# A change to a kernel

A Trainium2 kernel in raw Bass for eight cores. Each change is traced through the code before it is run; then its result is given, and at the end why.

## The inputs

From the reference program:

~~~python
kernel_name = 'mk_perceiver_d1_seqx_r2_bfb7d6'
~~~

The reference program's inputs, by name, type and shape, before any split over the cores:

~~~text
x: float32 [16, 64, 512]
ctx_768: float32 [16, 512, 384]
L0_xattn_Wq: float32 [512, 512]
L0_xattn_bq: float32 [512]
L0_xattn_Wk: float32 [384, 512]
L0_xattn_bk: float32 [512]
L0_xattn_Wv: float32 [384, 512]
L0_xattn_bv: float32 [512]
L0_xattn_Wo: float32 [512, 512]
L0_xattn_bo: float32 [512]
L0_attn_w_qkv: float32 [512, 3072]
L0_attn_w_out: float32 [1024, 512]
L0_attn_b_out: float32 [512]
L0_attn_ln_gamma: float32 [512]
L0_attn_ln_beta: float32 [512]
L0_ffn_W_fc: float32 [2048, 512]
L0_ffn_b_fc: float32 [2048]
L0_ffn_A_fc: float32 [16, 512]
L0_ffn_B_fc: float32 [2048, 16]
L0_ffn_W_proj: float32 [512, 2048]
L0_ffn_b_proj: float32 [512]
L0_ffn_A_proj: float32 [16, 2048]
L0_ffn_B_proj: float32 [512, 16]
~~~

## The kernel

This version passes the check below. Parts that the changes do not touch are left out, as marked.

~~~python
from contextlib import ExitStack
import numpy as np
import concourse.bass as bass
from concourse import mybir
from concourse.alu_op_type import AluOpType as ALU
ACT = mybir.ActivationFunctionType
F32 = mybir.dt.float32
F32R = mybir.dt.float32r
I32 = mybir.dt.int32
X, XY = mybir.AxisListType.X, mybir.AxisListType.XY
CORES = 8
P = 128
DMA = 16
BANK = 512
SBUF_FROM, SBUF_TO = 16512, 229144
B, Q, S, D, C = 2, 64, 512, 512, 384
TOK = B * Q
DC, CC, SC = D // P, C // P, S // P
HEADS, LHEADS, DH = 16, 32, 32
PAIRS = HEADS // 2
INNER = LHEADS * DH
G = INNER // P
F = 2048
FT = F // P
R = 16
LR = 32
SCALE = DH ** -0.5
CLAMP = 10000.0
REST = 1792
RESTS = 14
RING = 6
BY_VECTOR = (0, 6, 10)
VW = DH + 1
BY_SCALAR = 10
NANS = B * PAIRS + RESTS - len(BY_VECTOR)
QMAX = 127.0
MAGIC = 1.5 * 2.0 ** 23
LORA = 2.0
NORM_EPS = (1e-5, 1e-5, 1e-6, 1e-5)
PIECES = (4, 5, 0, 1, 2, 3)
class Arena:
    def __init__(self, nc, at, to):
        self.nc, self.at, self.to = nc, at, to
    def place(self, name, shape, dtype=F32):
        size = 4 * int(np.prod(shape[1:]))
        t = self.nc.alloc_sbuf_tensor_at(name, shape, dtype, offset=self.at)
        self.last = self.at
        self.at += -(-size // 32) * 32
        assert self.at <= self.to, (name, self.at, self.to)
        return t
    def over(self, name, shape, dtype):
        return self.nc.alloc_sbuf_tensor_at(name, shape, dtype, offset=self.last)
def perceiver(nc, a, out):
    with ExitStack() as st:
        def sem(name):
            return st.enter_context(nc.semaphore(name))
        pairs = [st.enter_context(nc.psum_tensor(f"banks{i}", [P, 2, BANK], F32)) for i in range(4)]
        keep = Arena(nc, SBUF_FROM, SBUF_TO)
        place = keep.place
# ... lines 60 to 67 left out
        bq, bk, bv = (col_biases[:, i, :] for i in range(3))
# ... lines 69 to 114 left out
        early = Arena(nc, ffw_at, keep.at)
        wkh, wk_raw = early.place("wkh", [P, CC, D], F32R), early.place("wk_raw", [P, CC, D])
        wkl = early.over("wkl", [P, CC, D], F32R)
        cth, ctl, ctx_raw = [], [], []
        for b in range(B):
            cth.append(early.place(f"cth{b}", [P, CC, S], F32R))
            ctx_raw.append(early.place(f"ctx_raw{b}", [P, CC, S]))
            ctl.append(early.over(f"ctl{b}", [P, CC, S], F32R))
        wvh, wvl = early.place("wvh", [P, CC, D], F32R), early.place("wvl", [P, CC, D], F32R)
        keys = [None, early.place("keys1", [P, PAIRS, S], F32R)]
        uniform_rows = early.place("uniform_rows", [2 * B, D])
        work_at = keep.at
        work_to = SBUF_TO
        cross = Arena(nc, work_at, work_to)
        keys[0] = cross.place("keys0", [P, PAIRS, S], F32R)
        vals = [cross.place(f"vals{b}", [P, SC, HEADS, VW]) for b in range(B)]
        qT = cross.place("qT", [P, DC, TOK])
        at = cross.over("at", [P, DC, B, Q], F32)
        q_high, q_low = (cross.place(n, [P, PAIRS, B, 2 * Q], F32R) for n in ("q_high", "q_low"))
        probs = [cross.place(f"probs{i}", [P, S]) for i in range(2)]
        probsT = [cross.place(f"probsT{i}", [P, S]) for i in range(2)]
        wv_raw = cross.place("wv_raw", [P, CC, D])
        latent = Arena(nc, work_at, work_to)
        wout = latent.place("wout", [P, G, D])
        qkT = latent.place("qkT", [P, 2 * G, TOK])
# ... lines 140 to 145 left out
        U, S_ps, T_ps, O_ps = ([pair[:, i, :] for i in range(2)] for pair in pairs)
# ... lines 147 to 160 left out
        q_ready, bq_scaled, q_biased, q_is_high, q_spread = sem("q_ready"), sem("bq_scaled"), sem("q_biased"), sem("q_is_high"), sem("q_spread")
        unit_ready, k_high, k_low, v_ready = sem("unit_ready"), sem("k_high"), sem("k_low"), sem("v_ready")
        scores_ready, rawmax_ready, max_ready, exp_done, clamped = (sem(n) for n in ("scores_ready", "rawmax_ready", "max_ready", "exp_done", "clamped"))
        turned, pv_ready, sum_inverted, out_taken = (sem(n) for n in ("turned", "pv_ready", "sum_inverted", "out_taken"))
        copied_by_dve, copied_by_act = sem("copied_by_dve"), sem("copied_by_act")
        nan_step, nan_summed = sem("nan_step"), sem("nan_summed")
        uniform_summed, uniform_copied, uniform_turned, uniform_ready, outs_turned, at_biased, at_ready = (sem(n) for n in ("uniform_summed", "uniform_copied", "uniform_turned", "uniform_ready", "outs_turned", "at_biased", "at_ready"))
# ... lines 168 to 176 left out
        u_ready, u_step, u_packed, u_summed = (sem(n) for n in ("u_ready", "u_step", "u_packed", "u_summed"))
        xT_is_high, xT_is_low = sem("xT_is_high"), sem("xT_is_low")
        h_ready, gelu_done, h_turned, h_is_high, h_is_low = (sem(n) for n in ("h_ready", "gelu_done", "h_turned", "h_is_high", "h_is_low"))
        hscale_ready, unscale_ready, unscale_turned = sem("hscale_ready"), sem("unscale_ready"), sem("unscale_turned")
        half_out, z_ready, o_ready = sem("half_out"), sem("z_ready"), sem("o_ready")
        block = st.enter_context(nc.Block())
        UNITS = [(kind, b, u) for b in range(B) for kind in ("keys", "values") for u in range(DC)]
        BESIDE = {0: [6], 1: [7], **{n: [n + 6] for n in range(2, 10)}}
        SEEN_BESIDE_BY_ACT = {1: (2,), 2: (3,), 3: (4,), 4: (5,), 6: (8,), 7: (9,), 8: (12,), 9: (13,)}
        SEEN_BESIDE_BY_DVE = {0: 0, 6: 6, 8: 10}
        WK_PARTS = slice(0, P), slice(P, 2 * P), slice(2 * P, D)
        def own(e):
            return slice(64 * e, 64 * e + 64)
        def unit_bank(w):
            return (U + S_ps)[w] if w < DC else U[w % 2]
        def used_up(w):
            kind, b, u = UNITS[w]
            return (k_low, 2 * (4 * b + u + 1)) if kind == "keys" else (v_ready, 4 * b + u + 1)
        def seen(i):
            pairs_before = sum(i >= v for v in BY_VECTOR)
            if any(i in (v, v + 1) for v in BY_VECTOR):
                return seen_by_dve, pairs_before
            return seen_by_act, i + 1 - 2 * pairs_before
        def turned_copied(n):
            return (copied_by_dve, n + 1) if n < BY_SCALAR else (copied_by_act, n + 1 - BY_SCALAR)
        def output_half(i):
            return slice((1 - i) * D // 2, (2 - i) * D // 2)
        def by_chunk(ap):
            return ap.rearrange("p (c n) -> p c n", c=4)
        def turned_norm(half):
            return norm_banks[half][:, 0:2 * P].rearrange("p (c n) -> p c n", c=2)
        def latent_values(k, b, e):
            to = lvals[b][64 * e:64 * e + 64, 8 * k:8 * k + 8, e, :]
            return to, S_ps[k][64 * b:64 * b + 64, :].rearrange("p (j e d) -> p j e d", j=8, e=2)[:, :, e, :]
        def all_maxima(w):
            return (S_ps[1], S_ps[0])[w][:, 0:P]
        def octet(o):
            return lprobs[:, 4 * (o // 2):4 * (o // 2) + 4, 2 * (o % 2):2 * (o % 2) + 2, :]
        def queries(r):
            return qT[32 * r:32 * r + 32].rearrange("p c (b q) -> p c b q", b=B)
        def placed_queries(t, r, at_rows):
            by_half = t[32 * at_rows:32 * at_rows + 32].rearrange("p (c i) b n -> p c i b n", i=2)
            return by_half[:, :, r // 2, :, (r % 2) * Q:(r % 2 + 1) * Q]
        def high_queries(r, at_rows):
            return placed_queries(q_high, r, at_rows)
        def low_queries(r):
            return placed_queries(q_low, r, r)
        @block.sync
        def _(sp):
            sp.dma_start(wk_raw[:, :, WK_PARTS[0]], a["wk"][:, :, WK_PARTS[0]]).then_inc(wk_loaded[0], DMA)
            for c in range(CC):
                sp.dma_start(ctx_raw[0][:, c, :], a["ctx"][:, 0, c, :]).then_inc(ctx0_loaded[c], DMA)
            for i in (1, 2):
                sp.dma_start(wk_raw[:, :, WK_PARTS[i]], a["wk"][:, :, WK_PARTS[i]]).then_inc(wk_loaded[i], DMA)
            sp.dma_start(resid[:], a["x"]).then_inc(x_loaded, DMA)
            sp.dma_start(col_biases[:], a["col_biases"]).then_inc(cols_loaded, DMA)
            sp.dma_start(wv_raw[:], a["wv"]).then_inc(wv_loaded, DMA)
            sp.dma_start(wq[:], a["wq"]).then_inc(wq_loaded, DMA)
            sp.dma_start(ctx_raw[1][:], a["ctx"][:, 1]).then_inc(ctx1_loaded, DMA)
            for i in range(RESTS):
                if i >= RING:
                    sp.wait_ge(*seen(i - RING))
                sp.dma_start(rest[(i + 2) % RING][:], a["rest"][:, i * REST:(i + 1) * REST]).then_inc(rest_loaded[(i + 2) % RING], DMA)
                if i == 8:
                    sp.dma_start(wo[:], a["wo"]).then_inc(wo_loaded, DMA)
                    sp.dma_start(bo_rows[:], a["bo"].partition_broadcast(P)).then_inc(bo_loaded, DMA)
            for piece, last in zip(PIECES, (9, 9, 11, 12, 13, 13)):
                sp.wait_ge(*seen(last))
                if last > 10:
                    sp.wait_ge(*seen(11))
                sp.dma_start(wqkv[:, piece], a["wqkv"][:, piece]).then_inc(wqkv_loaded[piece], DMA)
            sp.wait_ge(q_ready, 1)
            sp.dma_start(bout_row[:], a["b_out"].unsqueeze(0)).then_inc(rows_loaded, DMA)
            for n, t in (("gamma", gamma_rows), ("beta", beta_rows), ("b_proj", bproj_rows)):
                sp.dma_start(t[:], a[n].partition_broadcast(P)).then_inc(rows_loaded, DMA)
            sp.dma_start(aT_raw[:], a["aT"]).then_inc(lora_loaded, DMA)
            sp.wait_ge(unit_ready, len(UNITS))
            for i in range(4):
                sp.dma_start(wfc_raw[:, i, :], a["wfc"][:, i, :]).then_inc(wfc_loaded[i], DMA)
            sp.wait_ge(scores_ready, B * PAIRS)
            sp.dma_start(wout[:], a["wout"]).then_inc(wout_loaded, DMA)
            sp.wait_ge(piece_ready, 2)
            sp.dma_start(bfc_raw[:], a["b_fc"]).then_inc(bfc_loaded, DMA)
            for i in range(4):
                sp.dma_start(wpj_raw[:, 4 * i:4 * i + 4, 0:D], a["wpj"][:, 4 * i:4 * i + 4, :]).then_inc(wpj_loaded[i], DMA)
            sp.wait_ge(piece_ready, 6)
            sp.dma_start(bpj_raw[:], a["b_pj"]).then_inc(bpj_loaded, DMA)
            for i in range(2):
                sp.wait_ge(o_ready, i + 1)
                cols = output_half(i)
                sp.dma_start(out[:, cols], o_rows[:, cols]).then_inc(stored, DMA)
            sp.wait_ge(stored, 2 * DMA)
        @block.gpsimd
        def _(pool):
            pool.memset(ident[:], 0.0).then_inc(ident_ready, 1)
            pool.wait_ge(ident_ready, 1)
            pool.affine_select(out=ident[:], in_=ident[:], compare_op=ALU.not_equal, fill=1.0, base=0,
                               pattern=[[-1, P]], channel_multiplier=1).then_inc(ident_ready, 1)
            pool.memset(q_high[:].bitcast(F32), 0.0).then_inc(consts_set, 1)
            pool.memset(q_low[:].bitcast(F32), 0.0).then_inc(consts_set, 1)
            pool.memset(power[:], -0.5).then_inc(consts_set, 1)
            pool.memset(lowest[:], -CLAMP).then_inc(consts_set, 1)
            for b in range(B):
                pool.memset(vals[b][:, :, :, DH:VW], 1.0).then_inc(consts_set, 1)
            pool.wait_ge(consts_set, 6)
            def invert_deviation(k):
                pool.wait_ge(eps_added, k + 1)
                pool.tensor_tensor(rstd[:], variance[:], power[:], ALU.pow).then_inc(rstd_ready, 1)
            invert_deviation(0)
            pool.wait_ge(bo_loaded, DMA)
            pool.wait_ge(xn_ready, 2)
            pool.tensor_tensor(resid[:], resid[:], bo_rows[:], ALU.add).then_inc(x_biased, 1)
            invert_deviation(1)
            pool.wait_ge(xn_ready, 4)
            pool.wait_ge(pv_ready, B * PAIRS)
            for b in range(B):
                pool.memset(lvals[b][:], 0.0).then_inc(lvals_zeroed, 1)
            pool.wait_ge(rows_loaded, 4 * DMA)
            pool.tensor_tensor(resid[:], resid[:], beta_rows[:], ALU.add).then_inc(beta_added, 1)
            def lnormalise(o):
                pool.wait_ge(lsum_inverted, o + 1)
                pool.tensor_tensor(octet(o), octet(o), rowsum[o % 2][:].unsqueeze(3).to_broadcast((P, 4, 2, Q)), ALU.mult).then_inc(lnormed, 1)
            def fc_whole(i):
                pool.wait_ge(fc_rounded, i + 1)
                pool.tensor_scalar(wfc[:, i, :], wfc_raw[:, i, :], -MAGIC, 1.0, ALU.add, ALU.mult).then_inc(fc_ready, 1)
            lnormalise(0)
            lnormalise(1)
            fc_whole(0)
            lnormalise(2)
            lnormalise(3)
            fc_whole(1)
            fc_whole(2)
            invert_deviation(2)
            invert_deviation(3)
            pool.wait_ge(xn_ready, 6)
            pool.tensor_tensor(resid[:], resid[:], bproj_rows[:], ALU.add).then_inc(beta_added, 1)
            pool.wait_ge(beta_added, 2)
            pool.wait_ge(bpj_high, 1)
            rows = slice(2 * LR, 3 * LR)
            pool.tensor_tensor(b_pj[rows], bpj_raw[rows], b_pj[rows].bitcast(F32), ALU.subtract).then_inc(bpj_low, 1)
        @block.scalar
        def _(act):
            def see_rest(i):
                k = seen(i)[1]
                act.wait_ge(rest_loaded[(i + 2) % RING], (i // RING + 1) * DMA)
                act.activation(rest[(i + 2) % RING][:], rest[(i + 2) % RING][:], ACT.Copy, scale=0.0,
                               accum_out=nansum[:, B * PAIRS + k - 1:B * PAIRS + k]).then_inc(seen_by_act, 1)
            def unit(w):
                kind, b, u = UNITS[w]
                act.wait_ge(unit_ready, w + 1)
                if kind == "keys":
                    for e in range(2):
                        act.activation(keys[b][own(e), 2 * u + e, :], unit_bank(w)[own(e), :], ACT.Identity, bias=bk[own(e), u:u + 1]).then_inc(k_high, 1)
                else:
                    act.copy(vals[b][:, u, :, 0:DH], unit_bank(w)[:].rearrange("p (h d) -> p h d", h=HEADS)).then_inc(v_ready, 1)
            def take_norm(k):
                for half in range(2):
                    act.wait_ge(xn_turned, 2 * k + half + 1)
                    act.copy(xnT[:, 2 * half:2 * half + 2, :], turned_norm(half)).then_inc(xnT_ready, 1)
            def exponentials(n):
                act.wait_ge(max_ready, n + 1)
                if n >= 2:
                    act.wait_ge(turned, n - 1)
                act.activation(bounds[n % 2][:], lowest[:], ACT.Exp, bias=negmax[n % 2][:])
                act.activation(probs[n % 2][:], S_ps[n % 2][:], ACT.Exp, bias=negmax[n % 2][:],
                               accum_out=nansum[:, n:n + 1]).then_inc(exp_done, 1)
            def high_keys_weights(part):
                act.wait_ge(wk_loaded[part], DMA)
                act.copy(wkh[:, :, WK_PARTS[part]], wk_raw[:, :, WK_PARTS[part]]).then_inc(wk_high, 1)
            high_keys_weights(0)
            for c in range(CC):
# ... lines 348 to 356 left out
            act.wait_ge(wv_loaded, DMA)
            act.copy(wvh[:], wv_raw[:]).then_inc(wv_high, 1)
            act.wait_ge(q_ready, 1)
            act.wait_ge(bq_scaled, 1)
            for m in range(DC):
                act.activation(qT[:, m, :], T_ps[0][:, m * P:(m + 1) * P], ACT.Identity, bias=bqs[:, m:m + 1], scale=SCALE).then_inc(q_biased, 1)
            act.wait_ge(q_biased, DC)
            act.wait_ge(consts_set, 6)
            for r in range(4):
                act.copy(high_queries(r, r), queries(r)).then_inc(q_is_high, 1)
                if r == 1:
                    unit(3)
            unit(4)
            act.wait_ge(ctx1_loaded, DMA)
            for c in range(CC):
                act.activation(cth[1][:, c, :], ctx_raw[1][:, c, :], ACT.Copy, accum_out=ctxsum[:, c, 1:2]).then_inc(ctx_high, 1)
            def copy_turned(n):
                act.wait_ge(turned, n + 1)
                act.wait_ge(pv_ready, n - 1)
                act.copy(probsT[n % 2][:], T_ps[n % 2][:]).then_inc(copied_by_act, 1)
            unit(5)
            for n in range(B * PAIRS):
                exponentials(n)
                if n > BY_SCALAR:
                    copy_turned(n - 1)
                for w in BESIDE.get(n, ()):
                    unit(w)
                for i in SEEN_BESIDE_BY_ACT.get(n, ()):
                    see_rest(i)
            copy_turned(B * PAIRS - 1)
            act.wait_ge(rows_loaded, 4 * DMA)
            act.wait_ge(y_ready, 2)
            act.copy(ones_row[:], ones[0:1, :]).then_inc(bout_split, 1)
            act.copy(bout_high[:], bout_row[:]).then_inc(bout_split, 1)
            take_norm(1)
            def piece(k):
                act.wait_ge(piece_ready, k + 1)
                i = (0, 2, 1, 3)[k]
                act.copy(qkT[:, 4 * i:4 * i + 4, :], by_chunk((S_ps + T_ps)[k][:])).then_inc(piece_copied, 1)
            def values(k):
                act.wait_ge(piece_ready, 5 + k)
                act.wait_ge(lvals_zeroed, B)
                for b, e in ((0, 0), (0, 1), (1, 0), (1, 1)):
                    to, bank = latent_values(k, b, e)
                    act.copy(to, bank).then_inc(lvals_ready, 1)
            def lexp(o):
                act.wait_ge(shifted, o + 1)
                heads = octet(o).rearrange("p g r k -> p g (r k)")
                act.activation(heads, heads, ACT.Exp, scale=SCALE).then_inc(lexp_done, 1)
            def copy_lturned(o):
                act.wait_ge(lturned, o + 1)
                act.copy(lprobsT[:, 4 * o:4 * o + 4, :], by_chunk(T_ps[o % 2][:])).then_inc(lturned_copied, 1)
            def take_louts(half):
                act.wait_ge(lpv_ready, half + 1)
                act.copy(louts[:, 4 * half:4 * half + 4, :], by_chunk(S_ps[half][:])).then_inc(louts_ready, 1)
            def fc_round(i):
                act.activation(wfc_raw[:, i, :], wfc_raw[:, i, :], ACT.Copy, scale=winv[:, 0:1], bias=MAGIC).then_inc(fc_rounded, 1)
            def pj_round(i):
                act.activation(wpj_raw[:, 4 * i:4 * i + 4, 0:D], wpj_raw[:, 4 * i:4 * i + 4, 0:D], ACT.Copy, scale=winv[:, 1:2], bias=MAGIC).then_inc(pj_round_by_act, 1)
            piece(0)
            piece(1)
# ... lines 418 to 437 left out
            act.copy(aT[:, :, 0:R], aT_raw[:, 0:DC]).then_inc(a_high, 1)
            act.copy(wpj[:, :, D:D + R], aT_raw[:, DC:]).then_inc(a_high, 1)
            act.wait_ge(bfc_loaded, DMA)
            for half in range(2):
                act.copy(b_fc[:, half * F // 2:(half + 1) * F // 2], bfc_raw[:, half * F // 2:(half + 1) * F // 2]).then_inc(bfc_high, 1)
            act.wait_ge(bpj_loaded, DMA)
            act.copy(b_pj[:], bpj_raw[:]).then_inc(bpj_high, 1)
            for half in range(2):
                act.wait_ge(xn_turned, 4 + half + 1)
                act.copy(xT_high[:, 2 * half:2 * half + 2, :], turned_norm(half)).then_inc(xT_is_high, 1)
            act.wait_ge(scale_step, 6)
            pj_round(0)
            pj_round(2)
            act.activation(no_use[:], ident[:, 0:1], ACT.Gelu)
            def gelu(k):
                act.wait_ge(h_ready, k + 1)
                act.activation(h_rows[:, k * BANK:(k + 1) * BANK], (U + S_ps)[k][:], ACT.Gelu, scale=hscale[:]).then_inc(gelu_done, 1)
            def high(k):
                act.wait_ge(h_turned, k + 1)
                act.copy(h_high[:, 4 * k:4 * k + 4, :], by_chunk((T_ps + U)[k][:])).then_inc(h_is_high, 1)
            act.wait_ge(hscale_ready, 1)
            gelu(0)
# ... lines 460 to 467 left out
        def _(dve):
            def half_statistics(src, half):
                dve.bn_stats(stats[:, half, :], src).then_inc(half_seen, 1)
            def moments_of_halves(k):
                dve.wait_ge(half_seen, 2 * k + 2)
                dve.bn_aggr(moments[:], stats[:]).then_inc(moments_ready, 1)
                dve.wait_ge(moments_ready, k + 1)
                dve.tensor_scalar(variance[:], moments[:, 1:2], NORM_EPS[k], None, ALU.add).then_inc(eps_added, 1)
            def statistics(k):
                for half in range(2):
# ... lines 478 to 480 left out
            def normalise():
                for half in range(2):
                    cols = slice(half * D // 2, (half + 1) * D // 2)
                    dve.tensor_scalar(xn[:, cols], resid[:, cols], moments[:, 0:1], rstd[:], ALU.subtract, ALU.mult).then_inc(xn_ready, 1)
            def low(dst, raw, high, done):
                dve.tensor_tensor(dst, raw, high.bitcast(F32), ALU.subtract).then_inc(done, 1)
            def unit(w):
                kind, b, u = UNITS[w]
                if kind == "keys":
                    dve.wait_ge(k_high, 2 * (4 * b + u + 1))
                    for e in range(2):
                        dve.scalar_tensor_tensor(keys[b][own(1 - e), 2 * u + e, :], unit_bank(w)[own(e), :], bk[own(e), u:u + 1],
                                                 keys[b][own(e), 2 * u + e, :].bitcast(F32), ALU.add, ALU.subtract).then_inc(k_low, 1)
            def see_rest(i):
                first, second = rest[(i + 2) % RING], rest[(i + 3) % RING]
                k = seen(i)[1]
                for n in (i, i + 1):
                    dve.wait_ge(rest_loaded[(n + 2) % RING], (n // RING + 1) * DMA)
                at_k = NANS - len(BY_VECTOR) + k - 1
                dve.scalar_tensor_tensor(first[:], first[:], 0.0, second[:], ALU.mult, ALU.mult, accum_out=nansum[:, at_k:at_k + 1]).then_inc(seen_by_dve, 1)
            dve.memset(ones[:], 1.0).then_inc(ones_set, 1)
            def low_keys_weights(part):
                dve.wait_ge(wk_high, part + 1)
                low(wkl[:, :, WK_PARTS[part]], wk_raw[:, :, WK_PARTS[part]], wkh[:, :, WK_PARTS[part]], wk_low)
# ... lines 505 to 513 left out
            dve.wait_ge(cols_loaded, DMA)
            dve.tensor_scalar(bqs[:], bq, SCALE, None, ALU.mult).then_inc(bq_scaled, 1)
            unit(0)
            unit(1)
            unit(2)
            dve.wait_ge(wv_high, 1)
            low(wvl[:], wv_raw[:], wvh[:], wv_low)
            for r in range(4):
                dve.wait_ge(q_is_high, r + 1)
                dve.tensor_tensor(low_queries(r), queries(r), high_queries(r, r).bitcast(F32), ALU.subtract).then_inc(q_spread, 1)
                dve.tensor_copy(high_queries(r, r ^ 2), high_queries(r, r).bitcast(F32)).then_inc(q_spread, 1)
                if r == 1:
                    unit(3)
            def maximum(n):
                dve.wait_ge(scores_ready, n + 1)
                dve.tensor_reduce(rawmax[n % 2][:], S_ps[n % 2][:], X, ALU.max, negate=True).then_inc(rawmax_ready, 1)
                dve.wait_ge(rawmax_ready, n + 1)
                if n >= 2:
                    dve.wait_ge(exp_done, n - 1)
                dve.tensor_scalar(negmax[n % 2][:], rawmax[n % 2][:], CLAMP, -CLAMP, ALU.min, ALU.max).then_inc(max_ready, 1)
            def clamp(n):
                dve.wait_ge(exp_done, n + 1)
                dve.tensor_scalar(probs[n % 2][:], probs[n % 2][:], 1.0, bounds[n % 2][:], ALU.min, ALU.max).then_inc(clamped, 1)
            def copy_turned(n):
                dve.wait_ge(turned, n + 1)
                if n >= 2:
                    dve.wait_ge(pv_ready, n - 1)
                dve.tensor_copy(probsT[n % 2][:], T_ps[n % 2][:]).then_inc(copied_by_dve, 1)
            def take_outputs(g):
                b, half = g // 2, g % 2
                dve.wait_ge(pv_ready, 4 * g + 4)
                o = O_ps[g % 2][:, 0:4 * VW].rearrange("p (j d) -> p j d", j=4)
                dve.reciprocal(rsum[:], o[:, :, DH]).then_inc(sum_inverted, 1)
                dve.wait_ge(sum_inverted, g + 1)
                dst = outs[:, b, half * P:(half + 1) * P].rearrange("p (h e) -> p h e", h=4)
                dve.tensor_tensor(dst, o[:, :, 0:DH], rsum[:].unsqueeze(2).to_broadcast((P, 4, DH)), ALU.mult).then_inc(out_taken, 1)
            def bias_outputs(g):
                b, half = g // 2, g % 2
                chunks = slice(2 * half, 2 * half + 2)
                dve.wait_ge(outs_turned, g + 1)
                dve.tensor_tensor(at[:, chunks, b, :], U[b][:, half * P:(half + 1) * P].rearrange("p (k q) -> p k q", k=2),
                                  bv[:, chunks].unsqueeze(2).to_broadcast((P, 2, Q)), ALU.add).then_inc(at_biased, 1)
            def choose(chunks, batches):
                shape = (P, chunks.stop - chunks.start, batches.stop - batches.start, Q)
                dve.copy_predicated(at[:, chunks, batches], T_ps[0][:, 0:1].bitcast(I32).unsqueeze(1).unsqueeze(2).to_broadcast(shape),
                                    uniform[:, chunks, batches].unsqueeze(3).to_broadcast(shape)).then_inc(at_ready, 1)
            N = B * PAIRS
            maximum(0)
            for n in range(N):
                if n + 1 < N:
                    maximum(n + 1)
                if 0 < n <= BY_SCALAR:
                    copy_turned(n - 1)
                clamp(n)
                for w in BESIDE.get(n, ()):
                    unit(w)
                if n == 0:
                    dve.wait_ge(ctx_high, 2 * CC)
                    low(ctl[1][:], ctx_raw[1][:], cth[1][:], ctx_low)
                    dve.tensor_scalar(ctxmean[:], ctxsum[:], 1.0 / S, None, ALU.mult).then_inc(mean_ready, 1)
                    dve.wait_ge(mean_ready, 1)
                    dve.tensor_copy(mean_parts[:, :, 0, :], ctxmean[:]).then_inc(mean_ready, 1)
                    dve.wait_ge(mean_ready, 2)
                    low(mean_parts[:, :, 1, :], ctxmean[:], mean_parts[:, :, 0, :], mean_ready)
                    dve.wait_ge(ident_ready, 2)
                    dve.tensor_tensor(both_parts[:], ident[0:2 * B, 0:B], ident[0:2 * B, B:2 * B], ALU.add).then_inc(mean_ready, 1)
                if n in SEEN_BESIDE_BY_DVE:
                    see_rest(SEEN_BESIDE_BY_DVE[n])
                if n % 4 == 2 and n > 4:
                    take_outputs(n // 4 - 1)
                if n == 12:
                    dve.wait_ge(uniform_summed, 1)
                    dve.tensor_copy(uniform_rows[:], U[0][0:2 * B, :]).then_inc(uniform_copied, 1)
                if n == 14:
                    bias_outputs(0)
                    bias_outputs(1)
                    dve.wait_ge(uniform_turned, 1)
                    dve.tensor_tensor(uniform[:], U[0][:, DC * Q:DC * Q + DC * B].rearrange("p (k b) -> p k b", k=DC), bv.unsqueeze(2).to_broadcast((P, DC, B)), ALU.add).then_inc(uniform_ready, 1)
            dve.wait_ge(exp_done, N)
            dve.wait_ge(seen_by_act, RESTS - 2 * len(BY_VECTOR))
            dve.wait_ge(seen_by_dve, len(BY_VECTOR))
            dve.tensor_tensor(isnan[:], nansum[:], nansum[:], ALU.not_equal).then_inc(nan_step, 1)
            dve.wait_ge(nan_step, 1)
            dve.tensor_reduce(anynan[:], isnan[:], X, ALU.max).then_inc(nan_step, 1)
            bias_outputs(2)
            dve.wait_ge(nan_summed, 1)
# ... lines 600 to 608 left out
            for half in range(2):
                cols = slice(half * D // 2, (half + 1) * D // 2)
                dve.wait_ge(y_ready, half + 1)
                dve.tensor_tensor(resid[:, cols], y_banks[half][:, 0:D // 2], resid[:, cols], ALU.add).then_inc(x_ready, 1)
                dve.wait_ge(x_ready, half + 1)
                half_statistics(resid[:, cols], half)
# ... lines 615 to 619 left out
            def lmaximum(o):
                dve.wait_ge(lscores_ready, o + 1)
                s = lscore_banks[o % 2].rearrange("p r (g k) -> p r g k", g=G)[:, :, 4 * (o // 2):4 * (o // 2) + 4, :]
                dve.tensor_reduce(rowmax[o % 2][:], s, X, ALU.max).then_inc(lmax_ready, 1)
                dve.wait_ge(lmax_ready, o + 1)
                dve.tensor_tensor(octet(o).rearrange("p g r k -> p r g k"), s, rowmax[o % 2][:].unsqueeze(3).to_broadcast((P, 2, 4, Q)), ALU.subtract).then_inc(shifted, 1)
            def lsum(o):
                dve.wait_ge(lexp_done, o + 1)
                if o >= 2:
                    dve.wait_ge(lnormed, o - 1)
                dve.tensor_reduce(rowsum[o % 2][:], octet(o), X, ALU.add).then_inc(lsum_ready, 1)
                dve.wait_ge(lsum_ready, o + 1)
                dve.reciprocal(rowsum[o % 2][:], rowsum[o % 2][:]).then_inc(lsum_inverted, 1)
            def part_max(w, i, raw, loaded, axes=X):
                dve.wait_ge(loaded, DMA)
                dve.tensor_reduce(absmax[:, w, i:i + 1], raw, axes, ALU.max, apply_absolute_value=True).then_inc(part_seen, 1)
            def fc_part(i):
                part_max(0, i, wfc_raw[:, i, :], wfc_loaded[i])
            def fc_last_whole():
                dve.wait_ge(fc_rounded, 4)
                dve.tensor_scalar(wfc[:, 3, :], wfc_raw[:, 3, :], MAGIC, None, ALU.subtract).then_inc(fc_last_ready, 1)
            def pj_round(i):
                dve.tensor_scalar(wpj_raw[:, 4 * i:4 * i + 4, 0:D], wpj_raw[:, 4 * i:4 * i + 4, 0:D], winv[:, 1:2], MAGIC, ALU.mult, ALU.add).then_inc(pj_round_by_dve, 1)
            def pj_whole(i):
                dve.wait_ge((pj_round_by_act, pj_round_by_dve)[i % 2], i // 2 + 1)
                dve.tensor_scalar(wpj[:, 4 * i:4 * i + 4, 0:D], wpj_raw[:, 4 * i:4 * i + 4, 0:D], MAGIC, None, ALU.subtract).then_inc(pj_ready, 1)
            def pj_part(i):
                part_max(1, i, wpj_raw[:, 4 * i:4 * i + 4, 0:D], wpj_loaded[i], XY)
# ... lines 648 to 742 left out
            for i in range(2):
                cols = output_half(i)
                dve.wait_ge(z_ready, i + 1)
                dve.scalar_tensor_tensor(o_rows[:, cols], (S_ps[1], O_ps[1])[i][:, 0:D // 2], wscale[:, 1:2], (o_rows, resid)[i][:, cols], ALU.mult, ALU.add).then_inc(o_ready, 1)
        @block.tensor
        def _(pe):
            def unit(w):
                kind, b, u = UNITS[w]
                if w >= DC:
                    pe.wait_ge(*used_up(w - (DC if w < DC + 2 else 2)))
                cols = slice(u * P, (u + 1) * P)
                if kind == "keys":
                    ops = [(l[:, c, cols], r[:, c, :]) for c in range(CC) for l, r in ((wkh, cth[b]), (wkl, cth[b]), (wkh, ctl[b]))]
                else:
                    ops = [(l[:, c, cols], r[:, c, :]) for c in range(CC) for l, r in ((cth[b], wvh), (cth[b], wvl), (ctl[b], wvh))]
                if w < 3:
                    pe.wait_ge(wk_low, w + 1)
                if w == DC:
                    pe.wait_ge(wv_low, 1)
                if w == 2 * DC:
                    pe.wait_ge(ctx_low, CC + 1)
                for k, (l, r) in enumerate(ops):
                    if w == 0 and k % 3 == 0:
                        pe.wait_ge(ctx_low, k // 3 + 1)
                    mm = pe.matmul(unit_bank(w)[:], l, r, start=(k == 0), stop=(k == len(ops) - 1))
                mm.then_inc(unit_ready, 1)
            def turn_norm(k):
                for half in range(2):
# ... lines 771 to 774 left out
                    mm.then_inc(xn_turned, 1)
            def keep_warm(times, bank=S_ps[1]):
                for _ in range(times):
                    pe.matmul(bank[:, 0:P], ones[:], ones[:], start=True, stop=True)
# ... lines 779 to 787 left out
            for m in range(DC):
                for c in range(DC):
                    mm = pe.matmul(T_ps[0][:, m * P:(m + 1) * P], wq[:, c, m * P:(m + 1) * P], xnT[:, c, :], start=(c == 0), stop=(c == DC - 1))
            mm.then_inc(q_ready, 1)
            unit(3)
            unit(4)
            def scores(n):
                b, j = n // PAIRS, n % PAIRS
                if n < 2:
                    pe.wait_ge(q_spread, 4 * (n + 1))
                    pe.wait_ge(*used_up(n + 2))
                pe.wait_ge(k_low, 2 * (4 * b + j // 2 + 1))
                if n >= 2:
                    pe.wait_ge(exp_done, n - 1)
                pe.matmul(S_ps[n % 2][:], q_high[:, j, b, :], keys[b][:, j, :], start=True, stop=False)
                pe.matmul(S_ps[n % 2][:], q_low[:, j, b, :], keys[b][:, j, :], start=False, stop=True).then_inc(scores_ready, 1)
            def turn_probs(n):
                pe.wait_ge(clamped, n + 1)
                if n >= 2:
                    pe.wait_ge(*turned_copied(n - 2))
                for c in range(SC):
                    mm = pe.transpose(T_ps[n % 2][:, c * P:(c + 1) * P], probs[n % 2][:, c * P:(c + 1) * P], ident[:])
                mm.then_inc(turned, 1)
            def weighted_values(n):
                b, j, g = n // PAIRS, n % PAIRS, n // 4
                pe.wait_ge(*turned_copied(n))
                pe.wait_ge(v_ready, 4 * b + 4)
                if j % 4 == 0 and g >= 2:
                    pe.wait_ge(out_taken, g - 1)
                for c in range(SC):
                    for e in range(2):
                        head = vals[b][:, c].rearrange("p (g e j) d -> p g j e d", g=2, e=2)[:, j // 4, j % 4, e]
                        mm = pe.matmul(O_ps[g % 2][own(e), (j % 4) * VW:(j % 4 + 1) * VW], probsT[n % 2][:, c * P + e * Q:c * P + (e + 1) * Q], head,
                                       start=(c == 0), stop=(c == SC - 1))
                mm.then_inc(pv_ready, 1)
            def turn_outputs(g):
                b, half = g // 2, g % 2
                pe.wait_ge(out_taken, g + 1)
                pe.transpose(U[b][:, half * P:(half + 1) * P], outs[:, b, half * P:(half + 1) * P], ident[:]).then_inc(outs_turned, 1)
            def uniform_values(c):
                pe.wait_ge(mean_ready, 4)
                pe.wait_ge(*used_up(len(UNITS) - 2))
                for wv in (wvh, wvl):
                    mm = pe.matmul(U[0][0:2 * B, :], mean_parts[:, c].rearrange("p i b -> p (i b)"), wv[:, c, :], start=(c == 0 and wv is wvh), stop=(c == CC - 1 and wv is wvl))
                if c == CC - 1:
                    mm.then_inc(uniform_summed, 1)
            def turn_uniform():
                pe.wait_ge(uniform_copied, 1)
                for k in range(DC):
                    mm = pe.matmul(U[0][:, DC * Q + k * B:DC * Q + (k + 1) * B], uniform_rows[:, k * P:(k + 1) * P], both_parts[:], start=True, stop=True)
                mm.then_inc(uniform_turned, 1)
            def project_attention(half, chunks):
                for k in chunks:
                    mm = pe.matmul(y_banks[half][:, 0:D // 2], at[:, k].rearrange("p b q -> p (b q)"), wo[:, k, half * D // 2:(half + 1) * D // 2], start=(k == 0), stop=(k == DC - 1))
                    if k == DC - 1:
                        mm.then_inc(y_ready, 1)
            N = B * PAIRS
            scores(0)
            unit(5)
            for n in range(N):
                if n + 1 < N:
                    scores(n + 1)
                for w in BESIDE.get(n, ()):
                    unit(w)
                if n >= 13:
                    pe.wait_ge(*used_up(len(UNITS) - 1))
                    keep_warm(1, U[1])
                if n >= 1:
                    turn_probs(n - 1)
                if n >= 2:
                    weighted_values(n - 2)
                if 10 <= n < 10 + CC:
                    uniform_values(n - 10)
                if n == 13:
                    turn_uniform()
                    turn_outputs(0)
                    turn_outputs(1)
            turn_probs(N - 1)
            weighted_values(N - 2)
            turn_outputs(2)
            pe.wait_ge(nan_step, 2)
            pe.matmul(T_ps[0][:, 0:1], ones[:], anynan[:], start=True, stop=True).then_inc(nan_summed, 1)
            weighted_values(N - 1)
            pe.wait_ge(wo_loaded, DMA)
# ... lines 872 to 881 left out
            def piece(k):
                pe.wait_ge(wqkv_loaded[PIECES[k]], DMA)
                for m in range(4):
# ... lines 885 to 888 left out
                    if m == 3:
                        mm.then_inc(piece_ready, 1)
            def values(k, beside=None):
                pe.wait_ge(wqkv_loaded[PIECES[4 + k]], DMA)
                pe.wait_ge(piece_copied, k + 1)
# ... lines 894 to 912 left out
            def turn_maxima(w):
                pe.wait_ge(max_spread, w + 1)
                pe.matmul(all_maxima(w), ones[:], spread_max[:], start=True, stop=True).then_inc(allmax_turned, 1)
            def turn_lprobs(o):
                pe.wait_ge(lnormed, o + 1)
# ... lines 918 to 1004 left out
            def output_lora(half):
                bank = (S_ps[1], O_ps[1])[half]
                pe.matmul(bank[:, 0:D // 2], u_pj[:], b_pj[:, output_half(half)], start=(half == 0), stop=True).then_inc(z_ready, 1)
# ... lines 1008 to 1041 left out
SHAPES = {
# ... lines 1043 to 1047 left out
def chunks(w):
    return np.ascontiguousarray(w.reshape(-1, P, w.shape[1]).transpose(1, 0, 2))
def by_pair_group(v):
    return v.reshape(2, 4, 2, DH, *v.shape[1:]).swapaxes(1, 2).reshape(v.shape)
# ... lines 1052 to 1056 left out
def three_times(rows):
    padded = np.zeros((3, LR, rows.shape[1]), rows.dtype)
    padded[:, :len(rows)] = rows
    return padded.reshape(3 * LR, -1)
def columns(v):
    return v.reshape(DC, P).T
def kernel(x, ctx_768, L0_xattn_Wq, L0_xattn_bq, L0_xattn_Wk, L0_xattn_bk, L0_xattn_Wv, L0_xattn_bv, L0_xattn_Wo, L0_xattn_bo,
# ... lines 1064 to 1082 left out
    for core in range(CORES):
        own = slice(core * B, (core + 1) * B)
# ... lines 1085 to 1092 left out
    args = {name: nc.dram_tensor(f"{name}_dram", shape, F32, kind="ExternalInput").ap() for name, shape in SHAPES.items()}
    out = nc.dram_tensor("out_dram", (P, D), F32, kind="ExternalOutput").ap()
# ... lines 1095 to 1098 left out
~~~

## The check

Each version is built for the chip and then run in the instruction-level simulator with its race detector on. The run must end, and the outputs must be finite and agree with the reference within bounds. A version can fail by a data race, a semaphore race, a deadlock, NaN or inf, wrong values, a read of memory that it has not written, or a refusal by the build. The simulator fills memory that was never written with NaN and refuses most reads of bytes that still belong to an earlier tile. The race detector takes semaphore waits and drains, with what follows from them, as order. Queue order serves between TensorE's matmuls and transposes, except in the row-tile case below; on another engine it does not order a compute instruction's write after an earlier compute instruction's read, whatever the distance. It also counts as data races, when nothing orders them, two engines on one PSUM bank and 32-partition quadrant, reads included; two matmuls from different row tiles of one tiling mode into one bank and quadrant; and two Pool instructions in which different Q7 cores both read or both write the same 16 partitions, the cores being counted from each operand's start partition. A wait on an engine's compute instruction covers its earlier compute instructions. Most reads of SBUF or PSUM bytes last written under another tensor's name are refused, padding included.

## Change 1, to the kernel above

~~~diff
--- before.py
+++ after.py
@@ -31,7 +31,7 @@
 RING = 6
 BY_VECTOR = (0, 6, 10)
 VW = DH + 1
-BY_SCALAR = 10
+BY_SCALAR = (8, 10, 12, 14)
 NANS = B * PAIRS + RESTS - len(BY_VECTOR)
 QMAX = 127.0
 MAGIC = 1.5 * 2.0 ** 23
@@ -121,16 +121,16 @@
             ctx_raw.append(early.place(f"ctx_raw{b}", [P, CC, S]))
             ctl.append(early.over(f"ctl{b}", [P, CC, S], F32R))
         wvh, wvl = early.place("wvh", [P, CC, D], F32R), early.place("wvl", [P, CC, D], F32R)
-        keys = [None, early.place("keys1", [P, PAIRS, S], F32R)]
+        k_highs, k_lows = ([None, early.place(f"{n}1", [P, DC, S], F32R)] for n in ("k_highs", "k_lows"))
         uniform_rows = early.place("uniform_rows", [2 * B, D])
         work_at = keep.at
         work_to = SBUF_TO
         cross = Arena(nc, work_at, work_to)
-        keys[0] = cross.place("keys0", [P, PAIRS, S], F32R)
+        k_highs[0], k_lows[0] = (cross.place(f"{n}0", [P, DC, S], F32R) for n in ("k_highs", "k_lows"))
         vals = [cross.place(f"vals{b}", [P, SC, HEADS, VW]) for b in range(B)]
         qT = cross.place("qT", [P, DC, TOK])
         at = cross.over("at", [P, DC, B, Q], F32)
-        q_high, q_low = (cross.place(n, [P, PAIRS, B, 2 * Q], F32R) for n in ("q_high", "q_low"))
+        q_high, q_low = (cross.place(n, [P, DC, B, 2 * Q], F32R) for n in ("q_high", "q_low"))
         probs = [cross.place(f"probs{i}", [P, S]) for i in range(2)]
         probsT = [cross.place(f"probsT{i}", [P, S]) for i in range(2)]
         wv_raw = cross.place("wv_raw", [P, CC, D])
@@ -180,10 +180,12 @@
         hscale_ready, unscale_ready, unscale_turned = sem("hscale_ready"), sem("unscale_ready"), sem("unscale_turned")
         half_out, z_ready, o_ready = sem("half_out"), sem("z_ready"), sem("o_ready")
         block = st.enter_context(nc.Block())
-        UNITS = [(kind, b, u) for b in range(B) for kind in ("keys", "values") for u in range(DC)]
-        BESIDE = {0: [6], 1: [7], **{n: [n + 6] for n in range(2, 10)}}
-        SEEN_BESIDE_BY_ACT = {1: (2,), 2: (3,), 3: (4,), 4: (5,), 6: (8,), 7: (9,), 8: (12,), 9: (13,)}
-        SEEN_BESIDE_BY_DVE = {0: 0, 6: 6, 8: 10}
+        UNITS = [(kind, 0, u) for kind in ("keys", "values") for u in range(DC)]
+        UNITS += [("keys", 1, 0), ("keys", 1, 1)] + [("values", 1, u) for u in range(DC)] + [("keys", 1, 2), ("keys", 1, 3)]
+        TURNS = B * DC
+        BESIDE = {0: (5, 6), 1: (7, 8), 2: (9, 10), 3: (11, 12), 4: (13,), 5: (14,), 6: (15,)}
+        SEEN_BESIDE_BY_ACT = {1: (2, 3), 2: (4, 5), 3: (8,), 4: (9,), 6: (12,), 7: (13,)}
+        SEEN_BESIDE_BY_DVE = {0: 0, 3: 6, 5: 10}
         WK_PARTS = slice(0, P), slice(P, 2 * P), slice(2 * P, D)
         def own(e):
             return slice(64 * e, 64 * e + 64)
@@ -191,14 +193,15 @@
             return (U + S_ps)[w] if w < DC else U[w % 2]
         def used_up(w):
             kind, b, u = UNITS[w]
-            return (k_low, 2 * (4 * b + u + 1)) if kind == "keys" else (v_ready, 4 * b + u + 1)
+            return (k_low if kind == "keys" else v_ready), 4 * b + u + 1
         def seen(i):
             pairs_before = sum(i >= v for v in BY_VECTOR)
             if any(i in (v, v + 1) for v in BY_VECTOR):
                 return seen_by_dve, pairs_before
             return seen_by_act, i + 1 - 2 * pairs_before
         def turned_copied(n):
-            return (copied_by_dve, n + 1) if n < BY_SCALAR else (copied_by_act, n + 1 - BY_SCALAR)
+            by_act = sum(m <= n for m in BY_SCALAR)
+            return (copied_by_act, by_act) if n in BY_SCALAR else (copied_by_dve, n + 1 - by_act)
         def output_half(i):
             return slice((1 - i) * D // 2, (2 - i) * D // 2)
         def by_chunk(ap):
@@ -214,13 +217,8 @@
             return lprobs[:, 4 * (o // 2):4 * (o // 2) + 4, 2 * (o % 2):2 * (o % 2) + 2, :]
         def queries(r):
             return qT[32 * r:32 * r + 32].rearrange("p c (b q) -> p c b q", b=B)
-        def placed_queries(t, r, at_rows):
-            by_half = t[32 * at_rows:32 * at_rows + 32].rearrange("p (c i) b n -> p c i b n", i=2)
-            return by_half[:, :, r // 2, :, (r % 2) * Q:(r % 2 + 1) * Q]
-        def high_queries(r, at_rows):
-            return placed_queries(q_high, r, at_rows)
-        def low_queries(r):
-            return placed_queries(q_low, r, r)
+        def placed_queries(t, r):
+            return t[32 * r:32 * r + 32, :, :, (r % 2) * Q:(r % 2 + 1) * Q]
         @block.sync
         def _(sp):
             sp.dma_start(wk_raw[:, :, WK_PARTS[0]], a["wk"][:, :, WK_PARTS[0]]).then_inc(wk_loaded[0], DMA)
@@ -325,8 +323,7 @@
                 kind, b, u = UNITS[w]
                 act.wait_ge(unit_ready, w + 1)
                 if kind == "keys":
-                    for e in range(2):
-                        act.activation(keys[b][own(e), 2 * u + e, :], unit_bank(w)[own(e), :], ACT.Identity, bias=bk[own(e), u:u + 1]).then_inc(k_high, 1)
+                    act.activation(k_highs[b][:, u, :], unit_bank(w)[:], ACT.Identity, bias=bk[:, u:u + 1]).then_inc(k_high, 1)
                 else:
                     act.copy(vals[b][:, u, :, 0:DH], unit_bank(w)[:].rearrange("p (h d) -> p h d", h=HEADS)).then_inc(v_ready, 1)
             def take_norm(k):
@@ -363,7 +360,7 @@
             act.wait_ge(q_biased, DC)
             act.wait_ge(consts_set, 6)
             for r in range(4):
-                act.copy(high_queries(r, r), queries(r)).then_inc(q_is_high, 1)
+                act.copy(placed_queries(q_high, r), queries(r)).then_inc(q_is_high, 1)
                 if r == 1:
                     unit(3)
             unit(4)
@@ -374,16 +371,18 @@
                 act.wait_ge(turned, n + 1)
                 act.wait_ge(pv_ready, n - 1)
                 act.copy(probsT[n % 2][:], T_ps[n % 2][:]).then_inc(copied_by_act, 1)
-            unit(5)
-            for n in range(B * PAIRS):
-                exponentials(n)
-                if n > BY_SCALAR:
-                    copy_turned(n - 1)
-                for w in BESIDE.get(n, ()):
-                    unit(w)
-                for i in SEEN_BESIDE_BY_ACT.get(n, ()):
-                    see_rest(i)
-            copy_turned(B * PAIRS - 1)
+            for t in range(TURNS):
+                if 2 * t - 2 in BY_SCALAR:
+                    copy_turned(2 * t - 2)
+                exponentials(2 * t)
+                exponentials(2 * t + 1)
+                units, seen_here = BESIDE.get(t, ()), SEEN_BESIDE_BY_ACT.get(t, ())
+                for k in range(2):
+                    if k < len(units):
+                        unit(units[k])
+                    if k < len(seen_here):
+                        see_rest(seen_here[k])
+            copy_turned(B * PAIRS - 2)
             act.wait_ge(rows_loaded, 4 * DMA)
             act.wait_ge(y_ready, 2)
             act.copy(ones_row[:], ones[0:1, :]).then_inc(bout_split, 1)
@@ -487,10 +486,8 @@
             def unit(w):
                 kind, b, u = UNITS[w]
                 if kind == "keys":
-                    dve.wait_ge(k_high, 2 * (4 * b + u + 1))
-                    for e in range(2):
-                        dve.scalar_tensor_tensor(keys[b][own(1 - e), 2 * u + e, :], unit_bank(w)[own(e), :], bk[own(e), u:u + 1],
-                                                 keys[b][own(e), 2 * u + e, :].bitcast(F32), ALU.add, ALU.subtract).then_inc(k_low, 1)
+                    dve.wait_ge(k_high, 4 * b + u + 1)
+                    dve.scalar_tensor_tensor(k_lows[b][:, u, :], unit_bank(w)[:], bk[:, u:u + 1], k_highs[b][:, u, :].bitcast(F32), ALU.add, ALU.subtract).then_inc(k_low, 1)
             def see_rest(i):
                 first, second = rest[(i + 2) % RING], rest[(i + 3) % RING]
                 k = seen(i)[1]
@@ -520,8 +517,7 @@
             low(wvl[:], wv_raw[:], wvh[:], wv_low)
             for r in range(4):
                 dve.wait_ge(q_is_high, r + 1)
-                dve.tensor_tensor(low_queries(r), queries(r), high_queries(r, r).bitcast(F32), ALU.subtract).then_inc(q_spread, 1)
-                dve.tensor_copy(high_queries(r, r ^ 2), high_queries(r, r).bitcast(F32)).then_inc(q_spread, 1)
+                dve.tensor_tensor(placed_queries(q_low, r), queries(r), placed_queries(q_high, r).bitcast(F32), ALU.subtract).then_inc(q_spread, 1)
                 if r == 1:
                     unit(3)
             def maximum(n):
@@ -550,7 +546,7 @@
             def bias_outputs(g):
                 b, half = g // 2, g % 2
                 chunks = slice(2 * half, 2 * half + 2)
-                dve.wait_ge(outs_turned, g + 1)
+                dve.wait_ge(outs_turned, max(2, g + 1))
                 dve.tensor_tensor(at[:, chunks, b, :], U[b][:, half * P:(half + 1) * P].rearrange("p (k q) -> p k q", k=2),
                                   bv[:, chunks].unsqueeze(2).to_broadcast((P, 2, Q)), ALU.add).then_inc(at_biased, 1)
             def choose(chunks, batches):
@@ -558,16 +554,17 @@
                 dve.copy_predicated(at[:, chunks, batches], T_ps[0][:, 0:1].bitcast(I32).unsqueeze(1).unsqueeze(2).to_broadcast(shape),
                                     uniform[:, chunks, batches].unsqueeze(3).to_broadcast(shape)).then_inc(at_ready, 1)
             N = B * PAIRS
-            maximum(0)
-            for n in range(N):
-                if n + 1 < N:
-                    maximum(n + 1)
-                if 0 < n <= BY_SCALAR:
-                    copy_turned(n - 1)
-                clamp(n)
-                for w in BESIDE.get(n, ()):
+            for t in range(TURNS):
+                maximum(2 * t)
+                maximum(2 * t + 1)
+                for n in (2 * t - 2, 2 * t - 1):
+                    if n >= 0 and n not in BY_SCALAR:
+                        copy_turned(n)
+                clamp(2 * t)
+                clamp(2 * t + 1)
+                for w in BESIDE.get(t, ())[:1]:
                     unit(w)
-                if n == 0:
+                if t == 0:
                     dve.wait_ge(ctx_high, 2 * CC)
                     low(ctl[1][:], ctx_raw[1][:], cth[1][:], ctx_low)
                     dve.tensor_scalar(ctxmean[:], ctxsum[:], 1.0 / S, None, ALU.mult).then_inc(mean_ready, 1)
@@ -577,18 +574,20 @@
                     low(mean_parts[:, :, 1, :], ctxmean[:], mean_parts[:, :, 0, :], mean_ready)
                     dve.wait_ge(ident_ready, 2)
                     dve.tensor_tensor(both_parts[:], ident[0:2 * B, 0:B], ident[0:2 * B, B:2 * B], ALU.add).then_inc(mean_ready, 1)
-                if n in SEEN_BESIDE_BY_DVE:
-                    see_rest(SEEN_BESIDE_BY_DVE[n])
-                if n % 4 == 2 and n > 4:
-                    take_outputs(n // 4 - 1)
-                if n == 12:
+                if t in SEEN_BESIDE_BY_DVE:
+                    see_rest(SEEN_BESIDE_BY_DVE[t])
+                if t in (3, 5, 7):
+                    take_outputs((t - 3) // 2)
+                for w in BESIDE.get(t, ())[1:]:
+                    unit(w)
+                if t == 7:
                     dve.wait_ge(uniform_summed, 1)
                     dve.tensor_copy(uniform_rows[:], U[0][0:2 * B, :]).then_inc(uniform_copied, 1)
-                if n == 14:
                     bias_outputs(0)
                     bias_outputs(1)
                     dve.wait_ge(uniform_turned, 1)
                     dve.tensor_tensor(uniform[:], U[0][:, DC * Q:DC * Q + DC * B].rearrange("p (k b) -> p k b", k=DC), bv.unsqueeze(2).to_broadcast((P, DC, B)), ALU.add).then_inc(uniform_ready, 1)
+            copy_turned(N - 1)
             dve.wait_ge(exp_done, N)
             dve.wait_ge(seen_by_act, RESTS - 2 * len(BY_VECTOR))
             dve.wait_ge(seen_by_dve, len(BY_VECTOR))
@@ -791,16 +790,20 @@
             mm.then_inc(q_ready, 1)
             unit(3)
             unit(4)
-            def scores(n):
-                b, j = n // PAIRS, n % PAIRS
-                if n < 2:
-                    pe.wait_ge(q_spread, 4 * (n + 1))
-                    pe.wait_ge(*used_up(n + 2))
-                pe.wait_ge(k_low, 2 * (4 * b + j // 2 + 1))
-                if n >= 2:
-                    pe.wait_ge(exp_done, n - 1)
-                pe.matmul(S_ps[n % 2][:], q_high[:, j, b, :], keys[b][:, j, :], start=True, stop=False)
-                pe.matmul(S_ps[n % 2][:], q_low[:, j, b, :], keys[b][:, j, :], start=False, stop=True).then_inc(scores_ready, 1)
+            def scores(t):
+                b, u = t // DC, t % DC
+                pe.wait_ge(k_low, t + 1)
+                if t == 0:
+                    pe.wait_ge(q_spread, 4)
+                    for w in (2, 3):
+                        pe.wait_ge(*used_up(w))
+                else:
+                    pe.wait_ge(exp_done, 2 * t)
+                for k, (q_part, k_part) in enumerate(((q_high, k_highs), (q_high, k_lows), (q_low, k_highs))):
+                    for e in range(2):
+                        mm = pe.matmul(S_ps[e][:], q_part[own(e), u, b, :], k_part[b][own(e), u, :], start=(k == 0), stop=(k == 2))
+                        if k == 2:
+                            mm.then_inc(scores_ready, 1)
             def turn_probs(n):
                 pe.wait_ge(clamped, n + 1)
                 if n >= 2:
@@ -842,26 +845,28 @@
                     if k == DC - 1:
                         mm.then_inc(y_ready, 1)
             N = B * PAIRS
-            scores(0)
-            unit(5)
-            for n in range(N):
-                if n + 1 < N:
-                    scores(n + 1)
-                for w in BESIDE.get(n, ()):
+            for t in range(TURNS):
+                scores(t)
+                units = BESIDE.get(t, ())
+                if t >= 1:
+                    turn_probs(2 * t - 2)
+                    turn_probs(2 * t - 1)
+                for w in units[:1]:
                     unit(w)
-                if n >= 13:
+                if t >= 1:
+                    weighted_values(2 * t - 2)
+                    weighted_values(2 * t - 1)
+                for w in units[1:]:
+                    unit(w)
+                if t == 6:
+                    for c in range(CC):
+                        uniform_values(c)
+                if t == 7:
+                    turn_uniform()
                     pe.wait_ge(*used_up(len(UNITS) - 1))
-                    keep_warm(1, U[1])
-                if n >= 1:
-                    turn_probs(n - 1)
-                if n >= 2:
-                    weighted_values(n - 2)
-                if 10 <= n < 10 + CC:
-                    uniform_values(n - 10)
-                if n == 13:
-                    turn_uniform()
                     turn_outputs(0)
                     turn_outputs(1)
+            turn_probs(N - 2)
             turn_probs(N - 1)
             weighted_values(N - 2)
             turn_outputs(2)
~~~

### Trace

1. Hunks in order.
- `BY_SCALAR` becomes a tuple; this affects `turned_copied`, `copied_by_act`, `copied_by_dve`.
- `keys[b]` [P,8,512] is split into `k_highs[b]` and `k_lows[b]`, each [P,4,512]; `q_high` and `q_low` shrink to [P,4,2,128].
- `UNITS` is reordered, with new `TURNS` and `BESIDE` tables; `used_up` counts `k_low` once per unit.
- `placed_queries` loses its half index, and the duplicated high queries disappear.
- ACT: `unit` is one instruction; the loop runs two heads-pairs per turn.
- DVE: `unit` is one instruction, the loop is by turns, `bias_outputs` waits `max(2, g + 1)`, and `copy_turned(N - 1)` follows the loop.
- PE: `scores(t)` issues six K=64 matmuls into both S_ps banks; the loop is by turns and `keep_warm(1, U[1])` goes.

2. Space. Old `keys1` takes 8·512·4 = 16384 bytes; the new pair takes 2·4·512·4 = 16384. `early` ends where it did. In `cross`, `keys0` is likewise equal, so `vals`, `qT` and `at` keep their addresses. `q_high` and `q_low` fall from 8192 to 4096 each, so `probs`, `probsT` and `wv_raw` move down 8192. Nothing grows.

3. Query layout. `queries(r)` is [32, 4, 2, 64]; `t[32 * r:32 * r + 32, :, :, (r % 2) * Q:...]` has that shape. Rows `own(e)` hold r = 2e and 2e+1 in columns 0–63 and 64–127, the remainder being zero from Pool's memsets (`act.wait_ge(consts_set, 6)` precedes the copies). The product for pair 2u+e therefore separates its two heads as before. The sum is qh·kh + qh·kl + ql·kh, the same terms the old stacked form gave.

4. Are the K=64 matmuls in different row tiles a bank conflict? e=0 only writes `S_ps[0]` and e=1 only `S_ps[1]`, two banks of `pairs[1]`. The Trainium skill on PSUM says that different row tiles may not access one bank at once; here no bank has two. Each `start` clears bits only in its own bank, so interleaving the two groups is safe. Operands start at partitions 0 and 64 on both sides, legal row positions. The separate banks close it.

5. Semaphore counts. `UNITS`: 0–3 keys b0, 4–7 values b0, 8–9 keys b1 u0–1, 10–13 values b1, 14–15 keys b1 u2–3. The k-th key unit gives 4b+u+1 = 1..8 in this order, and values likewise. ACT, DVE and PE take units ascending. `w == 2 * DC` is still the first use of batch 1. `q_spread` now reaches 4, which PE awaits at t=0. DVE copies are 0–7, 9, 11, 13, 15, with counts 8, 9, 10, 11, 12; `turned_copied(9)` gives 10−1 = 9 and `turned_copied(15)` gives 16−4 = 12. ACT counts are 1–4 for 8, 10, 12, 14. All agree.

6. U banks. Unit 5 awaits unit 1's `k_low`; unit 6 awaits unit 4's `v_ready` 1. Unit 10 awaits `k_low` 5 from unit 8, unit 11 `k_low` 6, unit 12 `v_ready` 5, and 14 and 15 the values 12 and 13. DVE reads a key bank only after `k_high`, so ACT and DVE do not meet there.

7. First turns. PE t=0: `scores(0)` awaits `k_low` 1, 3, 4 and `q_spread` 4, then units 5 and 6. ACT issues exponentials 0 and 1, then units 5 and 6; DVE issues maxima 0 and 1, clamps, then `ctx_low`. PE t=1: `scores(1)` awaits `exp_done` 2; turns 0 and 1 await `clamped` 1 and 2; unit 7 precedes `weighted_values(0)`, which needs `v_ready` 4. ACT reaches unit 7 after exponentials 2 and 3, which need `turned` 1 and 2, already issued. Could DVE's unit 8 block this? DVE makes copies 0 and 1 first, so PE passes its weighted values and issues unit 8. No cycle.

8. Middle turn t=5. `scores(5)` needs `k_low` 6 (unit 9, turn 2) and `exp_done` 10. ACT `copy_turned(8)` awaits `turned` 9 and `pv_ready` 7, met by PE turn 4. DVE copies 9 with `pv_ready` 8. `weighted_values(8)` needs `v_ready` 8 (unit 13, turn 4) and `out_taken` 1 from turn 3. `take_outputs(1)` needs `pv_ready` 8. `scores(6)` and `scores(7)` get `k_low` 7 and 8 from units 14 and 15 in turns 5 and 6.

9. Last turn. PE t=6 ends with the uniform sums, after `used_up(14)` = `k_low` 7. In t=7 `weighted_values(12)` awaits `out_taken` 2 and ACT's third copy; neither depends on `uniform_copied`. DVE then takes outputs 2 (`pv_ready` 12) and copies `U[0]`; `turn_uniform` follows. `bias_outputs(0)` awaits `outs_turned` 2, so PE is past its `U[0]` writes, turn_uniform included, before DVE reads the bank. `used_up(15)` is awaited before `turn_outputs(2)` writes `U[1]`, so removing the warm matmul takes no needed wait.

10. Tail. Does the NaN matmul overwrite `T_ps[0]` while ACT copies turn 14? `weighted_values(14)` precedes it and awaits `copied_by_act` 4. `T_ps[1]` is released by `copied_by_dve` 12 ahead of `weighted_values(15)`. DVE's copy 15 awaits `turned` 16 and `pv_ready` 14, both before any PE wait on DVE's later work.

11. Reuse on one engine. `rawmax[0]` is rewritten by `maximum(2t)` after the previous turn's `rawmax_ready` 2t wait, which covers the earlier `negmax[0]` instruction; `rawmax[1]` follows the wait inside `maximum(2t)`. `negmax` awaits `exp_done` n−1. `rsum` at turn 5 is written after turn 4's `rawmax_ready` waits, which cover `take_outputs(0)`. `bounds` and `probs` await `turned` n−1, itself behind `clamped`. S_ps rewrites await `exp_done` 2t, which lies behind both DVE's and ACT's reads.

12. Rings. ACT still sees 2,3,4,5,8,9,12,13 and DVE 0,6,10, so `seen` holds. DVE's 10 and 11 need `seen(4)` and `seen(5)`, ACT turn 2; ACT's 12 needs `seen(6)`, DVE turn 3. SP never waits on a later turn for these.

13. Overlays. `wout` (16384 bytes at `work_at`) covers exactly the new keys of batch 0 and awaits `scores_ready` 16. `wfc_raw` awaits `unit_ready` 16, which follows all key and value reads; whether it reaches `wvh` depends on left-out placement, but those addresses did not move. The moved `probs` and `probsT` may lie under other latent tensors in left-out lines; Pool's printed reuse awaits `pv_ready` 16, and ACT's `qkT` awaits `piece_ready`, both after the final PE reads.

14. New operands. `k_lows` has one PSUM tensor, one SBUF tensor and a [P,1] scalar, all from partition 0. `low_queries`' replacement has both SBUF inputs on partition 32r. Every slice of `k_highs` and `k_lows` is written before the k_low wait in `scores`.

15. Weighing: no fault remains. The riskiest new access is the paired row-tile accumulation into S_ps, closed by `S_ps[e][:]` with `pe.wait_ge(exp_done, 2 * t)`. Residual doubt lies in left-out tail lines and builder acceptance of the K=64 F32R form. The forecast is a pass.

Verdict before the run: it passes the check (chance of passing: 85 in 100).

### Result

The version passed the check.

## Why change 1 passed

A near version failed with a data race:

~~~text
PsumBankConflict: PSUM bank conflict (core 0): DVE READ(banks0) and the earlier PE WRITE(banks0) both use PSUM bank 0, partitions 0-31, and nothing orders them: the earlier instruction is PE instruction #401 and engine DVE is only synchronized with PE instructions through #400.
Prior Instruction I-1486 :  PE Matmult wait:S[out_taken]>=2 out=[dt.float32@banks0_set+128:[[1024, 128], [1, 128]]] in=[dt.float32@ident_50_set:[[128, 128], [1, 128]], dt.float32@outs_53_set+128:[[512, 128], [1, 128]]] start_tensor_calc=True stop_tensor_calc=True is_transpose=True tile_size=(128, 128) tile_position=(0, 0)  update:S[outs_turned]++1
[cut]
~~~

From that version to this one:

~~~diff
--- before.py
+++ after.py
@@ -547,5 +547,5 @@
                 b, half = g // 2, g % 2
                 chunks = slice(2 * half, 2 * half + 2)
-                dve.wait_ge(outs_turned, g + 1)
+                dve.wait_ge(outs_turned, max(2, g + 1))
                 dve.tensor_tensor(at[:, chunks, b, :], U[b][:, half * P:(half + 1) * P].rearrange("p (k q) -> p k q", k=2),
                                   bv[:, chunks].unsqueeze(2).to_broadcast((P, 2, Q)), ALU.add).then_inc(at_biased, 1)
~~~

The closest place is `U[0]`, one PSUM bank. `turn_outputs(0)` and `turn_outputs(1)` write columns 0–127 and 128–255 of it, and `bias_outputs(0)` reads the first half. The rule comes from the check and the PSUM skill page: two engines on one bank and 32-partition quadrant need order, even at disjoint columns.

In the old kernel `bias_outputs(0)` waited only for `outs_turned` 1. DVE had, however, already passed `maximum(15)`. PE issued `scores(15)` at n = 14, after both turns at n = 13, and a wait on a compute instruction covers its engine's earlier compute instructions. Now `scores(7)` opens turn 7, ahead of `turn_uniform()` and both turns, so its wait no longer covers them. `dve.wait_ge(outs_turned, max(2, g + 1))` restores the order.

Without that line the near version raced. The prior instruction, PE #401, writes `banks0` at +128 from `outs` at +128 after `out_taken` 2, which is `turn_outputs(1)`. DVE was synchronized through #400, which fits a wait for `outs_turned` 1. The DVE instruction is cut from the message, but the repair changes only the wait before the add in `bias_outputs(0)`, so it is that add.

The simulator pass does not show a chip run; the chip was not run.

The trace in hindsight. Step 9 decided it: `outs_turned` 2 puts PE past its `U[0]` writes. It did not name the old cover, `maximum(15)`, and step 15 ranked the `S_ps` row tiles as riskier.

Step 13 is false where `unit_ready` 16 "follows all key and value reads": unit 15 is issued in turn 6 before `uniform_values`, which read `wvh` and `wvl`, and `scores(7)` reads `k_highs[1]` and `k_lows[1]` in turn 7.

In step 8 only `pv_ready` 7 is met by PE turn 4; `turned` 9 comes from `turn_probs(8)`, which PE issues in turn 5.

Step 13 also leaned on left-out placements. The pass settles, for the check, those overlays, the left-out tail and the builder's acceptance of the K=64 F32R matmuls.

To carry over. When a loop is regrouped so that an engine's instructions change order, check which waits had covered a second write to the same PSUM bank and quadrant only because it was issued before the awaited instruction, even where the columns differ.
